# A change to a kernel

A Trainium2 kernel in raw Bass. Each change is traced through the code before it is run; then its result is given, and at the end why.

## The inputs

The reference program's inputs, by name, type and shape:

~~~text
x: float32 [8, 2048, 64]
adj: int32 [2048, 2048]
L0_gnn_W_w: float32 [64, 64]
L0_gnn_W_b: float32 [64]
L0_gnn_a: float32 [128, 2048]
L1_gnn_Wh: float32 [4, 64, 64]
L1_gnn_bh: float32 [4, 64]
L1_gnn_Wo: float32 [64, 256]
L1_gnn_bo: float32 [64]
L1_gnn_gamma: float32 [64]
L1_gnn_beta: float32 [64]
~~~

## The kernel

This version passes the check below. Parts that the changes do not touch are left out, as marked.

~~~python
from contextlib import ExitStack, contextmanager
import concourse.bass as bass
from concourse import mybir
ALU = mybir.AluOpType
ACT = mybir.ActivationFunctionType
AX = mybir.AxisListType
F32 = mybir.dt.float32
F16 = mybir.dt.float16
BF16 = mybir.dt.bfloat16
I32 = mybir.dt.int32
U32 = mybir.dt.uint32
P = 128
B, N, D = 8, 2048, 64
H = 4
NT = N // P
BD = B * D
BANK = 512
SCALE = 32768.0
MASKED_SCORE = 1e16
EPS = 1e-5
LAYER1 = B * H
INSTANCES = LAYER1 + B
OPERAND_DMAS = 6
G = 4
UNITS = B * NT // G
FINISH_STEPS = 42
FLUSH = 5
LOG_SCALE = 10.397207708399179
OWN = 3 * BANK
HALF = NT // 2 * D
def build(nc, x, adj, w0, b0, a, wh, bh, wo, bo, gamma, beta, out):
    ctx = ExitStack()
    with ctx:
        def sb(name, shape, dt):
            return ctx.enter_context(nc.sbuf_tensor(name, shape, dt))
        def dram(name, shape, dt):
            return nc.dram_tensor(name, shape, dt, kind="Internal").ap()
        made = {}
        def sem(name):
            if name not in made:
                made[name] = ctx.enter_context(nc.semaphore(name))
            return made[name]
        hT_d = dram("hT_d", [INSTANCES * P, N], F16)
        h_d = dram("h_d", [P, INSTANCES, NT * P], F16)
        z_d = dram("z_d", [P, LAYER1, NT * P], F16)
        mask = sb("mask", [P, NT * N], BF16)
        xs = sb("xs", [P, B * NT * D], F32)
        x_btc = xs[:, :].rearrange("p (b t c) -> p b t c", b=B, t=NT)
        ident = sb("ident", [P, P], F32)
        ident16 = sb("ident16", [P, P], BF16)
        ident_h = sb("ident_h", [P, P], F16)
# ... lines 52 to 64 left out
        scores = sb("scores", [P, 2, N], F32)
        probs = sb("probs", [P, 2, N], F32)
        probsT = sb("probsT", [P, 2, 2, 4, BANK], F16)
        probsT_hi, probsT_lo = probsT[:, 0], probsT[:, 1]
        mask_slot = sb("mask_slot", [P, 2, N], BF16)
        outs = sb("outs", [P, 2, NT * D], F32)
        scratch = sb("scratch", [P, NT * D], F32)
        z_parts = scratch[:, :].bitcast(F16)
        neg_max0 = sb("neg_max0", [P, 2], F32)
        neg_max = sb("neg_max", [P, 2], F32)
        row_sum = sb("row_sum", [P, 2, NT], F32)
        row_inv = sb("row_inv", [P, 2, NT], F32)
# ... lines 77 to 89 left out
        high = probs[:, :, :].rearrange("p u n -> p (u n)").bitcast(BF16).rearrange("p (u n w) -> p u n w", u=2, w=2)[:, :, :, 1]
        highT = probsT[:, 0].rearrange("p u k n -> p u (k n)").bitcast(BF16)
        lowT = probsT[:, 1].rearrange("p u k n -> p u (k n)")
        low = mask_slot[:, :, :].bitcast(F16)
        shifted_max = sb("shifted_max", [P, 2], F32)
        ps = ctx.enter_context(nc.psum_tensor("ps", [P, 8, BANK], F32))
        block = ctx.enter_context(nc.Block())
        def pair(ap):
            return ap.rearrange("p (b c) -> p b c", c=D)
        def attention(first, last, eng, step, peeled=2):
            def apart(instance, parity, tiles, fresh):
                for t in tiles:
                    def tile(lag, t=t):
                        if t >= lag:
                            return parity, t - lag
                        return None if fresh else (1 - parity, NT + t - lag)
                    step((instance - LAYER1) * NT + t, t % 2, instance, t, parity, tile)
            def head(instance, parity, fresh=False):
                apart(instance, parity, range(2), fresh)
            def body(instance, parity, fresh=False):
                apart(instance, parity, range(2, peeled), fresh)
                with strided(eng, peeled, NT, 2) as t:
                    for u in range(2):
                        step((instance - LAYER1) * NT + t + u, u, instance, t + u, parity, lambda lag: (parity, t + u - lag))
            head(first, 0, True)
            body(first, 0, True)
            head(first + 1, 1)
            with strided(eng, first, last - 2, 2) as i:
                for k in range(2):
                    body(i + k + 1, 1 - k)
                    head(i + k + 2, k)
            body(last - 1, 1)
            for t in range(NT, NT + 3):
                step((last - 1 - LAYER1) * NT + t, t % 2, last - 1, None, 1, lambda lag: (1, t - lag) if t - lag < NT else None)
        def unrolled(eng, step):
            def run(i, p, fresh=False):
                for t in range(NT):
                    def back(lag, t=t):
                        if t >= lag:
                            return i, p, t - lag
                        return None if fresh else (i - 1, 1 - p, NT + t - lag)
                    step(i * NT + t, i, t, p, back)
            run(0, 0, True)
            with eng.Fori(0, LAYER1 // 2 - 1) as r:
                run(r * 2 + 1, 1)
                run(r * 2 + 2, 0)
            run(LAYER1 - 1, 1)
            for t in range(NT, NT + FLUSH):
                step((LAYER1 - 1) * NT + t, LAYER1, t, 0, lambda lag: (LAYER1 - 1, 1, t - lag) if t - lag < NT else None)
        @contextmanager
        def strided(eng, first, end, by):
            with eng.Fori(first // by, end // by) as i:
                yield i * by
        def col(ap, i, w=1):
            return ap[:, i * w:(i + 1) * w] if isinstance(i, int) else ap[:, bass.ts(i, w)]
        def gate(eng, name):
            eng.sem_inc(sem(f"{name}_gate"), 1)
        def since(eng, s, n):
            if not (isinstance(n, int) and n <= 0):
                eng.wait_ge(s, n)
        def stage16(buffer, u, at, n):
            return buffer[:, u, at // 2:(at + n) // 2].bitcast(F16)
        def x_parts(u):
            return stage16(scores, u, 0, G * P).rearrange("p (s k c) -> p s k c", s=G, k=2)
        def xT_parts(u):
            return stage16(scores, u, G * P, G * P)
        def z_in(u):
            return stage16(scores, u, 0, H * G * P)
        def zT_parts(u):
            return stage16(scores, u, H * G * P // 2 * 2, H * G * P)
        def h_parts(u):
            return stage16(probs, u, 0, H * G * P)
        def hT_parts(u):
            return stage16(probs, u, H * G * P, H * G * P)
        def banks16(bank, n):
            return ps[:, bank:bank + n, :].rearrange("p a n -> p (a n)").bitcast(F16)
        def outs_free(eng, instance):
            since(eng, sem("outs_taken"), instance - 1)
        def units(eng, step):
            step(0, 0)
            step(1, 1)
            with strided(eng, 2, UNITS - 2, 2) as k:
                for u in range(2):
                    step(k + u, u)
            step(UNITS - 2, 0)
            step(UNITS - 1, 1)
        def within(k):
            return not isinstance(k, int) or 0 <= k < UNITS
        ones16 = k_both[:, 1, 0:P]
        TURN_BANK = (4, 5, 6, 5)
        def high_bank(half):
            return ps[:, 4 + half, :].bitcast(BF16)
        def turns(g, u):
            return (g - u) * 8 + 16
        def out_slot(tt):
            return ps[:, 6 + tt // 4 % 2, tt % 4 * D:(tt % 4 + 1) * D]
        def value_sum(u):
            return scores[:, u, N // 2:N]
        def value_parts(u):
            return outs[:, u, :].bitcast(F16)
        def products(u):
            return ps[:, 2 + 2 * u:4 + 2 * u, :].rearrange("p a n -> p (a n)").rearrange("p (s h d) -> p s h d", s=G, h=H)
        def by_tiles(parts, part):
            return parts.rearrange("p (h s k d) -> p s h k d", h=H, s=G, k=2)[:, :, :, part, :]
        def tile_part(u, part):
            return h_parts(u)[:, 0:G * P].rearrange("p (s k d) -> p s k d", s=G, k=2)[:, :, part, :]
        def stores(k, u):
            return (k - u) * 8
        def half_x1(c):
            return col(xs, c, HALF)
        def half_out(b, half):
            return out[b].rearrange("(p t) c -> p (t c)", t=NT)[:, half * HALF:(half + 1) * HALF]
# ... lines 202 to 208 left out
            def grid(ap):
                return ap.rearrange("p (t c) -> p t c", c=D)
            def over_features(ap):
                return ap.rearrange("p (t o) -> p t o", o=1).to_broadcast([P, NT // 2, D])
            def row(k):
                return rows[:, k:k + 1, :].to_broadcast([P, NT // 2, D])
# ... lines 215 to 220 left out
            def signal(what, instruction, n):
                instruction.then_inc(sem(f"{name}_{what}"), 1)
                eng.wait_ge(sem(f"{name}_{what}"), n)
                gate(eng, name)
# ... lines 225 to 256 left out
                eng.sem_inc(sem("outs_taken"), 1)
# ... lines 258 to 261 left out
        def _(sp):
# ... lines 263 to 274 left out
            def load_adj(t, u):
                sp.dma_start(adj_slot[:, u, :],
                             adj.rearrange("(p t) m -> p (t m)", t=NT)[:, bass.ts(t, N)]).then_inc(sem(f"adj_loaded{u}"), 16)
# ... lines 278 to 303 left out
            def load_part(i, parity, k):
                s = sem(f"operands{parity}")
                if k == 5:
                    sp.dma_start(v_parts[:, parity, :], h_d[:, i, :] if isinstance(i, int) else h_d[:, bass.ds(i, 1), :]).then_inc(s, 16)
                    return
                to, half, part, rows_ = ((q_head, 0, 0, D), (q_tail, 0, 1, D), (k_both, 0, 0, P), (q_head, 1, 0, D), (q_tail, 1, 1, D))[k]
                at = i * P + part * D
                sp.dma_start(to[half * D:half * D + rows_, parity, :],
                             hT_d[at:at + rows_, :] if isinstance(i, int) else hT_d[bass.ds(at, rows_), :]).then_inc(s, 16)
            for i in range(2):
                for k in range(OPERAND_DMAS):
                    load_part(i, i, k)
            def step(g, u, instance, t, parity, tile):
                if t is None:
                    return
                if not (isinstance(g, int) and g == 0):
                    sp.wait_ge(sem("l2_masked1"), g)
                    gate(sp, "sp")
                sp.dma_start(mask_slot[:, 1 - u, :], col(mask, (t + 1) % NT, N)).then_inc(sem(f"mask_staged{1 - u}"), 16)
                k = t - 2 if isinstance(t, int) else OPERAND_DMAS
                if 0 <= k < OPERAND_DMAS and more(instance):
                    if k == 0:
                        sp.wait_ge(sem("l2_weighed"), (instance - LAYER1) * NT)
                        gate(sp, "sp")
                    load_part(instance + 1, 1 - parity, k)
            def more(instance):
                return not isinstance(instance, int) or instance not in (0, LAYER1 - 1, LAYER1, INSTANCES - 1)
            def store_z(i):
                sp.wait_ge(sem("outs_taken"), i + 1)
                gate(sp, "sp")
                sp.dma_start(z_d[:, i, :] if isinstance(i, int) else z_d[:, bass.ds(i, 1), :], z_parts).then_inc(sem("z_stored"), 16)
            def layer1_step(g, i, t, p, back):
                if t == 3 and not isinstance(i, int):
                    sp.wait_ge(sem("weighed"), i * NT)
                    gate(sp, "sp")
                    for k in range(OPERAND_DMAS):
                        load_part(i + 1, 1 - p, k)
                if t == 5 and not (isinstance(i, int) and i == 0):
                    store_z(i - 1)
                if back(2):
                    sp.wait_ge(sem("low_head"), g - 1)
                    gate(sp, "sp")
                    sp.wait_ge(sem("low_rest"), g - 1)
                    gate(sp, "sp")
                    since(sp, sem("weighed"), g - 3)
                    gate(sp, "sp")
                    sp.dma_start_transpose(lowT[:, t % 2, :].rearrange("p (c q) -> p c q", q=P), low[:, t % 2, :]).then_inc(sem(f"low_turned{t % 2}"), 16)
            unrolled(sp, layer1_step)
            store_z(LAYER1 - 1)
            sp.wait_ge(sem("z_stored"), 16 * LAYER1)
            def load_z(b, j):
                sp.dma_start(z_in(j % 2).rearrange("p (h n) -> p h n", h=H),
                             z_d[:, b * H:(b + 1) * H, j * G * P:(j + 1) * G * P] if isinstance(b, int) else
                             z_d[:, bass.ts(b, H), j * G * P:(j + 1) * G * P]).then_inc(sem(f"z_in{j % 2}"), 16)
            load_z(0, 0)
            load_z(0, 1)
            def serve_units(b, last):
                for j in range(NT // G):
                    u = j % 2
                    k = b * (NT // G) + j
                    if not (last and j >= 2):
                        sp.wait_ge(sem("p2_zT"), k + 1)
                        load_z(b + j // 2, (j + 2) % (NT // G))
                    sp.wait_ge(sem("p2_lo"), k + 1)
                    sp.dma_start(h_d[:, LAYER1 + b, j * G * P:(j + 1) * G * P] if isinstance(b, int) else
                                 h_d[:, bass.ds(b + LAYER1, 1), j * G * P:(j + 1) * G * P],
                                 h_parts(u)[:, 0:G * P]).then_inc(sem(f"h2_stored{u}"), 16)
                    sp.wait_ge(sem("p2_hT"), k + 1)
                    sp.dma_start(hT_d[(LAYER1 + b) * P:(LAYER1 + b + 1) * P, j * G * P:(j + 1) * G * P] if isinstance(b, int) else
                                 hT_d[bass.ts(b + LAYER1, P), j * G * P:(j + 1) * G * P],
                                 hT_parts(u)[:, 0:G * P]).then_inc(sem(f"h2T_stored{u}"), 16)
# ... lines 375 to 390 left out
        def _(pool):
# ... lines 392 to 416 left out
            def part_step(k, u):
# ... lines 418 to 422 left out
                gate(pool, "pool")
                pool.tensor_tensor(x_parts(u)[:, :, 1, :], x1, x_parts(u)[:, :, 0, :], ALU.subtract).then_inc(sem("x1_lo"), 1)
            def value_step(k, u):
                pool.wait_ge(sem("p1_value"), k + 1)
                gate(pool, "pool")
                since(pool, sem(f"h_stored{u}"), stores(k, u))
                gate(pool, "pool")
                v = value_sum(u).rearrange("p (s h d) -> p s h d", s=G, h=H)
                pool.tensor_copy(by_tiles(value_parts(u), 0), v).then_inc(sem("p1_value_hi"), 1)
                pool.wait_ge(sem("p1_value_hi"), k + 1)
                gate(pool, "pool")
                pool.tensor_tensor(by_tiles(value_parts(u), 1), v, by_tiles(value_parts(u), 0), ALU.subtract).then_inc(sem("p1_value_lo"), 1)
            def p1_step(k, u):
                part_step(k, u)
                if within(k - 2):
                    value_step(k - 2, u)
            units(pool, p1_step)
            value_step(UNITS - 2, 0)
            value_step(UNITS - 1, 1)
            def split_z(i, p, k):
                n = i * 4 + k + 1
                z = outs[:, p, k * 4 * D:(k + 1) * 4 * D].rearrange("p (t d) -> p t d", t=4)
                parts = z_parts.rearrange("p (t k d) -> p t k d", t=NT, k=2)[:, k * 4:(k + 1) * 4]
                inverses = row_inv[:, p, k * 4:(k + 1) * 4].rearrange("p (t o) -> p t o", o=1).to_broadcast([P, 4, D])
                pool.wait_ge(sem("z_leaky"), n)
                gate(pool, "pool")
                pool.wait_ge(sem("inverse"), n)
                gate(pool, "pool")
                pool.tensor_tensor(z, z, inverses, ALU.mult).then_inc(sem("z_scaled"), 1)
                pool.wait_ge(sem("z_scaled"), n)
                gate(pool, "pool")
                if k == 0:
                    since(pool, sem("z_stored"), i * 16)
                    gate(pool, "pool")
                pool.tensor_copy(parts[:, :, 0, :], z).then_inc(sem("z_hi"), 1)
                pool.wait_ge(sem("z_hi"), n)
                gate(pool, "pool")
                pool.tensor_tensor(parts[:, :, 1, :], z, parts[:, :, 0, :], ALU.subtract).then_inc(sem("outs_taken" if k == 3 else "z_lo"), 1)
            def layer1_step(g, i, t, p, back):
                u = 1 - t % 2
                if back(1):
                    pool.wait_ge(sem("exp_done"), g)
                    gate(pool, "pool")
                    if back(3):
                        pool.wait_ge(sem(f"low_turned{u}"), turns(g - 3, u))
                        gate(pool, "pool")
                    pool.tensor_tensor(low[:, u, N - OWN:N], probs[:, u, N - OWN:N], high[:, u, N - OWN:N], ALU.subtract).then_inc(sem("low_rest"), 1)
                if back(5) and back(5)[2] % 4 == 3:
                    split_z(back(5)[0], back(5)[1], back(5)[2] // 4)
            unrolled(pool, layer1_step)
            def half_batch(b, u, half):
                c = 2 * b + half
                pool.wait_ge(sem("l2_out_copied"), b * NT + (half + 1) * (NT // 2))
                pool.wait_ge(sem("l2_inverse"), b * NT + (half + 1) * (NT // 2))
                gate(pool, "pool")
                finish(pool, c, u, half, "f")
                pool.dma_start(half_out(b, half), half_x1(c)).then_inc(sem("out_stored"), 16)
            pool.wait_ge(sem("z_stored"), 16 * LAYER1)
            with strided(pool, 0, B - 2, 2) as b:
                for u in range(2):
                    for half in range(2):
# ... lines 484 to 492 left out
        def _(pe):
# ... lines 494 to 575 left out
            def step(g, u, instance, t, parity, tile):
                def half(c):
                    since(pe, sem(f"l2_masked{c}"), g)
                    for q in range(2):
                        o = ps[:, 2 * c + q, :]
                        w = slice((2 * c + q) * BANK, (2 * c + q + 1) * BANK)
                        k = col(k_both[:, parity], t, P)
                        pe.matmul(o, k, q_head[:, parity, w], start=True, stop=False)
                        last = pe.matmul(o, k, q_tail[:, parity, w], start=False, stop=True)
                    last.then_inc(sem(f"l2_scores{c}"), 1)
                new, old = tile(1), tile(2)
                def turn(q, slot):
                    for j in range(4):
                        c = 4 * q + j
                        last = pe.matmul(ps[:, TURN_BANK[q], j * P:(j + 1) * P], probs[:, slot, c * P:(c + 1) * P], ident[:, :],
                                         start=(j == 0), stop=(j == 3), is_transpose=True, skip_group_check=True)
                    last.then_inc(sem(f"l2_turned{q}"), 1)
                def weigh(q, lag):
                    pe.wait_ge(sem(f"l2_part_lo{q}"), g - lag + 1)
                    slot, held = (u - lag) % 2, tile(lag)[0]
                    for j in range(4):
                        c = 4 * q + j
                        w, v, v_tail = slice(j * P, (j + 1) * P), slice(c * P, c * P + D), slice(c * P + D, (c + 1) * P)
                        hi, lo = probsT_hi[:, slot, q, w], probsT_lo[:, slot, q, w]
                        pe.matmul(ps[:, 7, 0:D], hi, v_parts[:, held, v], start=(c == 0), stop=False)
                        pe.matmul(ps[:, 7, 0:D], hi, v_parts[:, held, v_tail], start=False, stop=False)
                        last = pe.matmul(ps[:, 7, 0:D], lo, v_parts[:, held, v], start=False, stop=(c == NT - 1))
                    return last
                if t is not None:
                    if isinstance(t, int) and t == 0:
                        pe.wait_ge(sem(f"operands{parity}"), (instance - parity) * (8 * OPERAND_DMAS) + 16 * OPERAND_DMAS)
                    half(0)
                if old:
                    pe.wait_ge(sem("l2_part_lo1"), g - 1)
                    turn(3, u)
                if t is not None:
                    half(1)
                if new:
                    pe.wait_ge(sem("l2_exp_done"), g)
                    since(pe, sem("l2_part_lo0"), g - 1)
                    turn(0, 1 - u)
                if tile(3):
                    weigh(2, 3)
                    weigh(3, 3).then_inc(sem("l2_weighed"), 1)
                if new:
                    since(pe, sem("l2_part_lo3"), g - 1)
                    turn(1, 1 - u)
                    since(pe, sem("l2_part_lo2"), g - 1)
                    turn(2, 1 - u)
                if old:
                    since(pe, sem("l2_out_copied"), g - 2)
                    weigh(0, 2)
                    weigh(1, 2)
            def layer1_step(g, i, t, p, back):
                u = t % 2
                live = t < NT
                turning = back(2)
                if live and t == 0:
                    pe.wait_ge(sem(f"operands{p}"), (i - p) * (8 * OPERAND_DMAS) + 16 * OPERAND_DMAS)
                if back(4):
                    old, held, tt = back(4)
                    pe.wait_ge(sem(f"low_turned{u}"), turns(g - 4, u))
                    for c in range(NT):
                        added = pe.matmul(out_slot(tt), lowT[:, u, c * P:(c + 1) * P], v_parts[:, held, c * P:c * P + D],
                                          start=False, stop=(c == NT - 1))
                    added.then_inc(sem("weighed"), 1)
                if live:
                    since(pe, sem("masked0"), g)
                    since(pe, sem("masked1"), g)
                    for b in range(4):
                        rows_ = slice(b % 2 * D, (b % 2 + 1) * D)
                        pe.matmul(ps[:, b, :], q_head[rows_, p, t * P:(t + 1) * P], q_tail[rows_, p, b * BANK:(b + 1) * BANK], start=True, stop=False)
                for half in range(2):
                    if live:
                        for b in (2 * half, 2 * half + 1):
                            scored = pe.matmul(ps[:, b, :], k_both[:, p, t * P:(t + 1) * P], q_head[:, p, b * BANK:(b + 1) * BANK],
                                               start=False, stop=True)
                        scored.then_inc(sem(f"scores{half}"), 1)
                    if turning:
                        if half == 0:
                            pe.wait_ge(sem("exp_done"), g - 1)
                        since(pe, sem(f"high_copied{half}"), g - 2)
                        for j in range(8):
                            key = (8 * half + j) * P
                            flipped = pe.transpose(high_bank(half)[:, j * P:(j + 1) * P], high[:, u, key:key + P], ident16[:, :])
                        flipped.then_inc(sem(f"turned{half}"), 1)
                if back(3):
                    old, held, tt = back(3)
                    if tt % 4 == 0:
                        since(pe, sem("out_copied"), old * 4 + tt // 4 - 1)
                    for c in range(NT):
                        if c % 8 == 0:
                            pe.wait_ge(sem(f"high_copied{c // 8}"), g - 2)
                        w = highT[:, 1 - u, c * P:(c + 1) * P]
                        pe.matmul(out_slot(tt), w, v_parts[:, held, c * P:c * P + D], start=(c == 0), stop=False)
                        added = pe.matmul(out_slot(tt), w, v_parts[:, held, c * P + D:(c + 1) * P], start=False, stop=False)
                    added.then_inc(sem("high_weighed"), 1)
            unrolled(pe, layer1_step)
            def turn_z(k, u):
                pe.wait_ge(sem(f"z_in{u}"), (k - u) * 8 + 16)
                since(pe, sem("p2_zT_a"), k - 1)
                since(pe, sem("p2_zT_b"), k - 1)
                for c in range(H * G):
                    last = pe.transpose(banks16(2 * u, 2)[:, c * P:(c + 1) * P], z_in(u)[:, c * P:(c + 1) * P], ident_h[:, :])
                last.then_inc(sem("p2_zT"), 1)
            def turn_h2(k, u):
                pe.wait_ge(sem("p2_lo"), k + 1)
                since(pe, sem("p2_hT"), k - 1)
                for s in range(G):
                    last = pe.transpose(banks16(6 + u, 1)[:, s * P:(s + 1) * P], h_parts(u)[:, s * P:(s + 1) * P], ident_h[:, :])
                last.then_inc(sem("p2_turned"), 1)
            def p2_step(k, u):
                pe.wait_ge(sem("p2_zT_a"), k + 1)
                pe.wait_ge(sem("p2_zT_b"), k + 1)
                since(pe, sem("p2_lo"), k - 1)
                for s in range(G):
                    for h in range(H):
                        for part in range(2):
                            last = pe.matmul(ps[:, 4 + u, s * D:(s + 1) * D], zT_parts(u)[:, (h * G + s) * P:(h * G + s + 1) * P],
                                             w16[:, 1, part, h * D:(h + 1) * D],
                                             start=(h == 0 and part == 0), stop=(h == H - 1 and part == 1))
                last.then_inc(sem("p2_h"), 1)
                if within(k + 1):
                    turn_z(k + 1, 1 - u)
                if within(k - 1):
                    turn_h2(k - 1, 1 - u)
# ... lines 702 to 706 left out
        def _(act):
# ... lines 708 to 744 left out
            def step(g, u, instance, t, parity, tile):
                if isinstance(t, int) and t == 2:
                    outs_free(act, instance)
                if tile(1):
                    old, tt = tile(1)
                    act.wait_ge(sem("l2_masked1"), g)
                    since(act, sem("l2_turned3"), g - 2)
                    act.activation(probs[:, 1 - u, :], scores[:, 1 - u, :], ACT.Exp, bias=neg_max[:, 1 - u:2 - u], scale=-1.0,
                                   accum_out=col(row_sum[:, old], tt)).then_inc(sem("l2_exp_done"), 1)
                def head(q, slot, n):
                    act.wait_ge(sem(f"l2_turned{q}"), n)
                    act.activation(probsT_hi[:, slot, q, :], ps[:, TURN_BANK[q], :], ACT.Copy, scale=SCALE).then_inc(sem(f"l2_part_hi{q}"), 1)
                if tile(2):
                    head(3, u, g - 1)
                if tile(1):
                    head(0, 1 - u, g)
                if tile(3):
                    old, tt = tile(3)
                    act.wait_ge(sem("l2_weighed"), g - 2)
                    act.activation(col(outs[:, old], tt, D), ps[:, 7, 0:D], ACT.Copy, scale=1.0 / SCALE).then_inc(sem("l2_out_copied"), 1)
                if tile(1):
                    head(1, 1 - u, g)
                    head(2, 1 - u, g)
            def layer1_step(g, i, t, p, back):
                u = t % 2
                if back(1):
                    old, held, tt = back(1)
                    act.wait_ge(sem("max_shifted"), g)
                    since(act, sem("turned1"), g - 2)
                    since(act, sem("low_rest"), g - 2)
                    since(act, sem("low_head"), g - 2)
                    act.activation(probs[:, 1 - u, :], scores[:, 1 - u, :], ACT.Exp, bias=shifted_max[:, 1 - u:2 - u], scale=-1.0,
                                   accum_out=row_sum[:, held, tt:tt + 1]).then_inc(sem("exp_done"), 1)
                if back(4) and back(4)[2] % 4 == 3:
                    old, held, tt = back(4)
                    k = tt // 4
                    act.wait_ge(sem("weighed"), g - 3)
                    act.copy(outs[:, held, k * 4 * D:(k + 1) * 4 * D], ps[:, 6 + k % 2, 0:4 * D]).then_inc(sem("out_copied"), 1)
                if back(2):
                    since(act, sem("high_weighed"), g - 3)
                    act.wait_ge(sem("turned1"), g - 1)
                    act.copy(highT[:, u, N // 2:N], high_bank(1)).then_inc(sem("high_copied1"), 1)
            unrolled(act, layer1_step)
            def copy_zT(k, u):
                act.wait_ge(sem("p2_zT"), k + 1)
                since(act, sem("p2_h"), k - 1)
                act.copy(zT_parts(u)[:, 0:2 * G * P], banks16(2 * u, 1)).then_inc(sem("p2_zT_a"), 1)
            def p2_step(k, u):
                act.wait_ge(sem("p2_h"), k + 1)
                since(act, sem("p2_turned"), k - 1)
                since(act, sem(f"h2_stored{u}"), stores(k, u))
                act.copy(tile_part(u, 0), ps[:, 4 + u, 0:G * D].rearrange("p (s d) -> p s d", s=G)).then_inc(sem("p2_hi"), 1)
                if within(k + 1):
                    copy_zT(k + 1, 1 - u)
                if within(k - 1):
                    copy_h2T(k - 1, 1 - u)
            def copy_h2T(k, u):
                act.wait_ge(sem("p2_turned"), k + 1)
                since(act, sem(f"h2T_stored{u}"), stores(k, u))
                act.copy(hT_parts(u)[:, 0:G * P], banks16(6 + u, 1)[:, 0:G * P]).then_inc(sem("p2_hT"), 1)
            copy_zT(0, 0)
            units(act, p2_step)
            copy_h2T(UNITS - 1, 1)
            attention(LAYER1, INSTANCES, act, step, 4)
        @block.vector
        def _(dve):
# ... lines 811 to 845 left out
            def over(ap):
                return ap.rearrange("p (b o) -> p b o", o=1).to_broadcast([P, B, D])
# ... lines 848 to 911 left out
            def step(g, u, instance, t, parity, tile):
                def masked(c):
                    dve.wait_ge(sem(f"l2_scores{c}"), g + 1)
                    if c == 1:
                        dve.wait_ge(sem("l2_masked0"), g + 1)
                    w = slice(c * 2 * BANK, (c + 1) * 2 * BANK)
                    if c == 0:
                        dve.wait_ge(sem(f"mask_staged{u}"), (g - u) * 8 + 16)
                        since(dve, sem("l2_exp_done"), g - 1)
                    gate(dve, "dve")
                    start = 3.0e38 if c == 0 else neg_max0[:, u:u + 1]
                    dve.tensor_tensor_reduce(scores[:, u, w], ps[:, 2 * c:2 * c + 2, :].rearrange("p a n -> p (a n)"), mask_slot[:, u, w],
                                             -1.0, start, ALU.add, ALU.min,
                                             (neg_max0 if c == 0 else neg_max)[:, u:u + 1]).then_inc(sem(f"l2_masked{c}"), 1)
                def remainder(q, slot, n):
                    dve.wait_ge(sem(f"l2_part_hi{q}"), n)
                    dve.scalar_tensor_tensor(probsT_lo[:, slot, q, :], ps[:, TURN_BANK[q], :], SCALE, probsT_hi[:, slot, q, :],
                                             ALU.mult, ALU.subtract).then_inc(sem(f"l2_part_lo{q}"), 1)
                if t is not None:
                    masked(0)
                if tile(2):
                    remainder(3, u, g - 1)
                if t is not None:
                    masked(1)
                if tile(1):
                    for q in range(3):
                        remainder(q, 1 - u, g)
                if isinstance(t, int) and t == 1:
                    outs_free(dve, instance)
                if tile(1):
                    new, tt = tile(1)
                    dve.wait_ge(sem("l2_exp_done"), g)
                    dve.reciprocal(col(row_inv[:, new], tt), col(row_sum[:, new], tt)).then_inc(sem("l2_inverse"), 1)
            def layer1_step(g, i, t, p, back):
                u = t % 2
                if back(2):
                    dve.wait_ge(sem("turned0"), g - 1)
                    since(dve, sem("high_weighed"), g - 3)
                    dve.tensor_copy(highT[:, u, 0:N // 2], high_bank(0)).then_inc(sem("high_copied0"), 1)
                for c in range(2):
                    if t < NT:
                        dve.wait_ge(sem(f"scores{c}"), g + 1)
                        if c == 0:
                            since(dve, sem("exp_done"), g - 1)
                        else:
                            dve.wait_ge(sem("masked0"), g + 1)
                        gate(dve, "dve")
                        w = slice(c * 2 * BANK, (c + 1) * 2 * BANK)
                        start = 3.0e38 if c == 0 else neg_max0[:, u:u + 1]
                        dve.tensor_tensor_reduce(scores[:, u, w], ps[:, 2 * c:2 * c + 2, :].rearrange("p a n -> p (a n)"),
                                                 mask[:, t * N + c * 2 * BANK:t * N + (c + 1) * 2 * BANK], -1.0, start, ALU.add, ALU.min,
                                                 (neg_max0 if c == 0 else neg_max)[:, u:u + 1]).then_inc(sem(f"masked{c}"), 1)
                if back(5) and back(5)[2] % 4 == 3:
                    old, held, tt = back(5)
                    k = tt // 4
                    dve.wait_ge(sem("out_copied"), old * 4 + k + 1)
                    four = outs[:, held, k * 4 * D:(k + 1) * 4 * D]
                    dve.scalar_tensor_tensor(four, four, 0.2, four, ALU.mult, ALU.max).then_inc(sem("z_leaky"), 1)
                if t < NT:
                    dve.wait_ge(sem("masked1"), g + 1)
                    dve.tensor_scalar(shifted_max[:, u:u + 1], neg_max[:, u:u + 1], LOG_SCALE, None, ALU.add).then_inc(sem("max_shifted"), 1)
                if back(1):
                    dve.wait_ge(sem("exp_done"), g)
                    if back(3):
                        dve.wait_ge(sem(f"low_turned{1 - u}"), turns(g - 3, 1 - u))
                    dve.tensor_tensor(low[:, 1 - u, 0:N - OWN], probs[:, 1 - u, 0:N - OWN], high[:, 1 - u, 0:N - OWN],
                                      ALU.subtract).then_inc(sem("low_head"), 1)
                if back(2):
                    old, held, tt = back(2)
                    if tt % 4 == 3:
                        dve.reciprocal(row_inv[:, held, tt - 3:tt + 1], row_sum[:, held, tt - 3:tt + 1]).then_inc(sem("inverse"), 1)
            dve.wait_ge(sem("mask_ready"), NT)
            unrolled(dve, layer1_step)
            def copy_zT(k, u):
                dve.wait_ge(sem("p2_zT"), k + 1)
                since(dve, sem("p2_h"), k - 1)
                dve.tensor_copy(zT_parts(u)[:, 2 * G * P:4 * G * P], banks16(2 * u + 1, 1)).then_inc(sem("p2_zT_b"), 1)
            def p2_step(k, u):
                dve.wait_ge(sem("p2_hi"), k + 1)
                dve.tensor_tensor(tile_part(u, 1), ps[:, 4 + u, 0:G * D].rearrange("p (s d) -> p s d", s=G), tile_part(u, 0),
                                  ALU.subtract).then_inc(sem("p2_lo"), 1)
                if within(k + 1):
                    copy_zT(k + 1, 1 - u)
            copy_zT(0, 0)
            units(dve, p2_step)
            attention(LAYER1, INSTANCES, dve, step)
            dve.wait_ge(sem("l2_out_copied"), B * NT)
# ... lines 999 to 1001 left out
_INS = ['x', 'adj', 'L0_gnn_W_w', 'L0_gnn_W_b', 'L0_gnn_a', 'L1_gnn_Wh', 'L1_gnn_bh', 'L1_gnn_Wo', 'L1_gnn_bo',
        'L1_gnn_gamma', 'L1_gnn_beta']
def kernel(**inputs):
# ... lines 1005 to 1010 left out
    for name in _INS:
        v = _np.ascontiguousarray(inputs[name])
        arrays[f"in_{name}"] = v
        args.append(nc.dram_tensor(f"in_{name}", v.shape, _mybir.dt.from_np(v.dtype), kind="ExternalInput").ap())
    args.append(nc.dram_tensor("out_0", (B, N, D), F32, kind="ExternalOutput").ap())
# ... lines 1016 to 1019 left out
~~~

## The check

Each version is built for the chip and then run in the instruction-level simulator with its race detector on. The run must end, and the outputs must be finite and agree with the reference within bounds. A version can fail by a data race, a semaphore race, a deadlock, NaN or inf, wrong values, a read of memory that it has not written, or a refusal by the build. The simulator fills memory that was never written with NaN and refuses most reads of bytes that still belong to an earlier tile. The race detector takes semaphore waits and drains, with what follows from them, as order. Queue order serves between TensorE's matmuls and transposes, except in the row-tile case below; on another engine it does not order a compute instruction's write after an earlier compute instruction's read, whatever the distance. It also counts as data races, when nothing orders them, two engines on one PSUM bank and 32-partition quadrant, reads included; two matmuls from different row tiles of one tiling mode into one bank and quadrant; and two Pool instructions in which different Q7 cores both read or both write the same 16 partitions, the cores being counted from each operand's start partition. A wait on an engine's compute instruction covers its earlier compute instructions. Most reads of SBUF or PSUM bytes last written under another tensor's name are refused, padding included.

## Change 1, to the kernel above

~~~diff
--- before.py
+++ after.py
@@ -26,7 +26,6 @@
 FINISH_STEPS = 42
 FLUSH = 5
 LOG_SCALE = 10.397207708399179
-OWN = 3 * BANK
 HALF = NT // 2 * D
 def build(nc, x, adj, w0, b0, a, wh, bh, wo, bo, gamma, beta, out):
     ctx = ExitStack()
@@ -42,7 +41,7 @@
             return made[name]
         hT_d = dram("hT_d", [INSTANCES * P, N], F16)
         h_d = dram("h_d", [P, INSTANCES, NT * P], F16)
-        z_d = dram("z_d", [P, LAYER1, NT * P], F16)
+        z_d = dram("z_d", [P, LAYER1, NT * D], F32)
         mask = sb("mask", [P, NT * N], BF16)
         xs = sb("xs", [P, B * NT * D], F32)
         x_btc = xs[:, :].rearrange("p (b t c) -> p b t c", b=B, t=NT)
@@ -69,7 +68,6 @@
         mask_slot = sb("mask_slot", [P, 2, N], BF16)
         outs = sb("outs", [P, 2, NT * D], F32)
         scratch = sb("scratch", [P, NT * D], F32)
-        z_parts = scratch[:, :].bitcast(F16)
         neg_max0 = sb("neg_max0", [P, 2], F32)
         neg_max = sb("neg_max", [P, 2], F32)
         row_sum = sb("row_sum", [P, 2, NT], F32)
@@ -130,9 +128,11 @@
                         return None if fresh else (i - 1, 1 - p, NT + t - lag)
                     step(i * NT + t, i, t, p, back)
             run(0, 0, True)
-            with eng.Fori(0, LAYER1 // 2 - 1) as r:
-                run(r * 2 + 1, 1)
-                run(r * 2 + 2, 0)
+            run(1, 1)
+            run(2, 0)
+            with nc.Fori(0, LAYER1 // 2 - 2, engines=(eng.engine,), hint_back_edge=True) as r:
+                run(r * 2 + 3, 1)
+                run(r * 2 + 4, 0)
             run(LAYER1 - 1, 1)
             for t in range(NT, NT + FLUSH):
                 step((LAYER1 - 1) * NT + t, LAYER1, t, 0, lambda lag: (LAYER1 - 1, 1, t - lag) if t - lag < NT else None)
@@ -154,7 +154,13 @@
         def xT_parts(u):
             return stage16(scores, u, G * P, G * P)
         def z_in(u):
+            return outs[:, u, :]
+        def z_split(u, part):
+            return stage16(scores, u, 0, H * G * P).rearrange("p (c k d) -> p c k d", k=2, d=D)[:, :, part, :]
+        def z_parts(u):
             return stage16(scores, u, 0, H * G * P)
+        def z_columns(u):
+            return z_in(u).rearrange("p (c d) -> p c d", d=D)
         def zT_parts(u):
             return stage16(scores, u, H * G * P // 2 * 2, H * G * P)
         def h_parts(u):
@@ -328,33 +334,39 @@
                     load_part(instance + 1, 1 - parity, k)
             def more(instance):
                 return not isinstance(instance, int) or instance not in (0, LAYER1 - 1, LAYER1, INSTANCES - 1)
-            def store_z(i):
-                sp.wait_ge(sem("outs_taken"), i + 1)
+            def store_z(i, p):
+                sp.wait_ge(sem("out_copied"), i * 4 + 4)
                 gate(sp, "sp")
-                sp.dma_start(z_d[:, i, :] if isinstance(i, int) else z_d[:, bass.ds(i, 1), :], z_parts).then_inc(sem("z_stored"), 16)
+                sp.dma_start(z_d[:, i, :] if isinstance(i, int) else z_d[:, bass.ds(i, 1), :], outs[:, p, :]).then_inc(sem(f"z_stored{p}"), 16)
             def layer1_step(g, i, t, p, back):
-                if t == 3 and not isinstance(i, int):
-                    sp.wait_ge(sem("weighed"), i * NT)
-                    gate(sp, "sp")
-                    for k in range(OPERAND_DMAS):
-                        load_part(i + 1, 1 - p, k)
-                if t == 5 and not (isinstance(i, int) and i == 0):
-                    store_z(i - 1)
-                if back(2):
-                    sp.wait_ge(sem("low_head"), g - 1)
-                    gate(sp, "sp")
-                    sp.wait_ge(sem("low_rest"), g - 1)
-                    gate(sp, "sp")
-                    since(sp, sem("weighed"), g - 3)
-                    gate(sp, "sp")
-                    sp.dma_start_transpose(lowT[:, t % 2, :].rearrange("p (c q) -> p c q", q=P), low[:, t % 2, :]).then_inc(sem(f"low_turned{t % 2}"), 16)
+                u = t % 2
+                for half in range(2):
+                    if back(2):
+                        sp.wait_ge(sem(f"low{half}"), g - 1)
+                        gate(sp, "sp")
+                        if half == 0:
+                            since(sp, sem("weighed"), g - 3)
+                            gate(sp, "sp")
+                        w = slice(half * N // 2, (half + 1) * N // 2)
+                        sp.dma_start_transpose(lowT[:, u, w].rearrange("p (c q) -> p c q", q=P), low[:, u, w]).then_inc(sem(f"low_turned{half}{u}"), 16)
+                k = t - 3
+                if 0 <= k < OPERAND_DMAS and not (isinstance(i, int) and i in (0, LAYER1 - 1, LAYER1)):
+                    if k == 0:
+                        sp.wait_ge(sem("high_weighed"), i * NT)
+                        gate(sp, "sp")
+                        sp.wait_ge(sem("weighed"), i * NT)
+                        gate(sp, "sp")
+                    load_part(i + 1, 1 - p, k)
+                if t == 10 and not (isinstance(i, int) and i == 0):
+                    store_z(i - 1, 1 - p)
             unrolled(sp, layer1_step)
-            store_z(LAYER1 - 1)
-            sp.wait_ge(sem("z_stored"), 16 * LAYER1)
+            store_z(LAYER1 - 1, 1)
+            for u in range(2):
+                sp.wait_ge(sem(f"z_stored{u}"), 8 * LAYER1)
             def load_z(b, j):
                 sp.dma_start(z_in(j % 2).rearrange("p (h n) -> p h n", h=H),
-                             z_d[:, b * H:(b + 1) * H, j * G * P:(j + 1) * G * P] if isinstance(b, int) else
-                             z_d[:, bass.ts(b, H), j * G * P:(j + 1) * G * P]).then_inc(sem(f"z_in{j % 2}"), 16)
+                             z_d[:, b * H:(b + 1) * H, j * G * D:(j + 1) * G * D] if isinstance(b, int) else
+                             z_d[:, bass.ts(b, H), j * G * D:(j + 1) * G * D]).then_inc(sem(f"z_in{j % 2}"), 16)
             load_z(0, 0)
             load_z(0, 1)
             def serve_units(b, last):
@@ -362,7 +374,7 @@
                     u = j % 2
                     k = b * (NT // G) + j
                     if not (last and j >= 2):
-                        sp.wait_ge(sem("p2_zT"), k + 1)
+                        sp.wait_ge(sem("p2_zlo"), k + 1)
                         load_z(b + j // 2, (j + 2) % (NT // G))
                     sp.wait_ge(sem("p2_lo"), k + 1)
                     sp.dma_start(h_d[:, LAYER1 + b, j * G * P:(j + 1) * G * P] if isinstance(b, int) else
@@ -439,37 +451,23 @@
             units(pool, p1_step)
             value_step(UNITS - 2, 0)
             value_step(UNITS - 1, 1)
-            def split_z(i, p, k):
-                n = i * 4 + k + 1
-                z = outs[:, p, k * 4 * D:(k + 1) * 4 * D].rearrange("p (t d) -> p t d", t=4)
-                parts = z_parts.rearrange("p (t k d) -> p t k d", t=NT, k=2)[:, k * 4:(k + 1) * 4]
-                inverses = row_inv[:, p, k * 4:(k + 1) * 4].rearrange("p (t o) -> p t o", o=1).to_broadcast([P, 4, D])
-                pool.wait_ge(sem("z_leaky"), n)
-                gate(pool, "pool")
-                pool.wait_ge(sem("inverse"), n)
-                gate(pool, "pool")
-                pool.tensor_tensor(z, z, inverses, ALU.mult).then_inc(sem("z_scaled"), 1)
-                pool.wait_ge(sem("z_scaled"), n)
-                gate(pool, "pool")
-                if k == 0:
-                    since(pool, sem("z_stored"), i * 16)
-                    gate(pool, "pool")
-                pool.tensor_copy(parts[:, :, 0, :], z).then_inc(sem("z_hi"), 1)
-                pool.wait_ge(sem("z_hi"), n)
-                gate(pool, "pool")
-                pool.tensor_tensor(parts[:, :, 1, :], z, parts[:, :, 0, :], ALU.subtract).then_inc(sem("outs_taken" if k == 3 else "z_lo"), 1)
             def layer1_step(g, i, t, p, back):
                 u = 1 - t % 2
                 if back(1):
                     pool.wait_ge(sem("exp_done"), g)
                     gate(pool, "pool")
-                    if back(3):
-                        pool.wait_ge(sem(f"low_turned{u}"), turns(g - 3, u))
-                        gate(pool, "pool")
-                    pool.tensor_tensor(low[:, u, N - OWN:N], probs[:, u, N - OWN:N], high[:, u, N - OWN:N], ALU.subtract).then_inc(sem("low_rest"), 1)
-                if back(5) and back(5)[2] % 4 == 3:
-                    split_z(back(5)[0], back(5)[1], back(5)[2] // 4)
+                    for half in range(2):
+                        if back(3):
+                            pool.wait_ge(sem(f"low_turned{half}{u}"), turns(g - 3, u))
+                            gate(pool, "pool")
+                        w = slice(half * N // 2, (half + 1) * N // 2)
+                        pool.tensor_tensor(low[:, u, w], probs[:, u, w], high[:, u, w], ALU.subtract).then_inc(sem(f"low{half}"), 1)
             unrolled(pool, layer1_step)
+            def p2_step(k, u):
+                pool.wait_ge(sem("p2_zhi"), k + 1)
+                gate(pool, "pool")
+                pool.tensor_tensor(z_split(u, 1), z_columns(u), z_split(u, 0), ALU.subtract).then_inc(sem("p2_zlo"), 1)
+            units(pool, p2_step)
             def half_batch(b, u, half):
                 c = 2 * b + half
                 pool.wait_ge(sem("l2_out_copied"), b * NT + (half + 1) * (NT // 2))
@@ -477,7 +475,6 @@
                 gate(pool, "pool")
                 finish(pool, c, u, half, "f")
                 pool.dma_start(half_out(b, half), half_x1(c)).then_inc(sem("out_stored"), 16)
-            pool.wait_ge(sem("z_stored"), 16 * LAYER1)
             with strided(pool, 0, B - 2, 2) as b:
                 for u in range(2):
                     for half in range(2):
@@ -634,8 +631,9 @@
                     pe.wait_ge(sem(f"operands{p}"), (i - p) * (8 * OPERAND_DMAS) + 16 * OPERAND_DMAS)
                 if back(4):
                     old, held, tt = back(4)
-                    pe.wait_ge(sem(f"low_turned{u}"), turns(g - 4, u))
                     for c in range(NT):
+                        if c % 8 == 0:
+                            pe.wait_ge(sem(f"low_turned{c // 8}{u}"), turns(g - 4, u))
                         added = pe.matmul(out_slot(tt), lowT[:, u, c * P:(c + 1) * P], v_parts[:, held, c * P:c * P + D],
                                           start=False, stop=(c == NT - 1))
                     added.then_inc(sem("weighed"), 1)
@@ -672,11 +670,11 @@
                     added.then_inc(sem("high_weighed"), 1)
             unrolled(pe, layer1_step)
             def turn_z(k, u):
-                pe.wait_ge(sem(f"z_in{u}"), (k - u) * 8 + 16)
+                pe.wait_ge(sem("p2_zlo"), k + 1)
                 since(pe, sem("p2_zT_a"), k - 1)
                 since(pe, sem("p2_zT_b"), k - 1)
                 for c in range(H * G):
-                    last = pe.transpose(banks16(2 * u, 2)[:, c * P:(c + 1) * P], z_in(u)[:, c * P:(c + 1) * P], ident_h[:, :])
+                    last = pe.transpose(banks16(2 * u, 2)[:, c * P:(c + 1) * P], z_parts(u)[:, c * P:(c + 1) * P], ident_h[:, :])
                 last.then_inc(sem("p2_zT"), 1)
             def turn_h2(k, u):
                 pe.wait_ge(sem("p2_lo"), k + 1)
@@ -771,15 +769,9 @@
                     old, held, tt = back(1)
                     act.wait_ge(sem("max_shifted"), g)
                     since(act, sem("turned1"), g - 2)
-                    since(act, sem("low_rest"), g - 2)
-                    since(act, sem("low_head"), g - 2)
+                    since(act, sem("low1"), g - 2)
                     act.activation(probs[:, 1 - u, :], scores[:, 1 - u, :], ACT.Exp, bias=shifted_max[:, 1 - u:2 - u], scale=-1.0,
                                    accum_out=row_sum[:, held, tt:tt + 1]).then_inc(sem("exp_done"), 1)
-                if back(4) and back(4)[2] % 4 == 3:
-                    old, held, tt = back(4)
-                    k = tt // 4
-                    act.wait_ge(sem("weighed"), g - 3)
-                    act.copy(outs[:, held, k * 4 * D:(k + 1) * 4 * D], ps[:, 6 + k % 2, 0:4 * D]).then_inc(sem("out_copied"), 1)
                 if back(2):
                     since(act, sem("high_weighed"), g - 3)
                     act.wait_ge(sem("turned1"), g - 1)
@@ -798,11 +790,19 @@
                     copy_zT(k + 1, 1 - u)
                 if within(k - 1):
                     copy_h2T(k - 1, 1 - u)
+                if within(k + 2):
+                    head_z(k + 2, u)
             def copy_h2T(k, u):
                 act.wait_ge(sem("p2_turned"), k + 1)
                 since(act, sem(f"h2T_stored{u}"), stores(k, u))
                 act.copy(hT_parts(u)[:, 0:G * P], banks16(6 + u, 1)[:, 0:G * P]).then_inc(sem("p2_hT"), 1)
+            def head_z(k, u):
+                act.wait_ge(sem("p2_leaky"), k + 1)
+                since(act, sem("p2_zT"), k - 1)
+                act.copy(z_split(u, 0), z_columns(u)).then_inc(sem("p2_zhi"), 1)
+            head_z(0, 0)
             copy_zT(0, 0)
+            head_z(1, 1)
             units(act, p2_step)
             copy_h2T(UNITS - 1, 1)
             attention(LAYER1, INSTANCES, act, step, 4)
@@ -944,10 +944,6 @@
                     dve.reciprocal(col(row_inv[:, new], tt), col(row_sum[:, new], tt)).then_inc(sem("l2_inverse"), 1)
             def layer1_step(g, i, t, p, back):
                 u = t % 2
-                if back(2):
-                    dve.wait_ge(sem("turned0"), g - 1)
-                    since(dve, sem("high_weighed"), g - 3)
-                    dve.tensor_copy(highT[:, u, 0:N // 2], high_bank(0)).then_inc(sem("high_copied0"), 1)
                 for c in range(2):
                     if t < NT:
                         dve.wait_ge(sem(f"scores{c}"), g + 1)
@@ -961,25 +957,28 @@
                         dve.tensor_tensor_reduce(scores[:, u, w], ps[:, 2 * c:2 * c + 2, :].rearrange("p a n -> p (a n)"),
                                                  mask[:, t * N + c * 2 * BANK:t * N + (c + 1) * 2 * BANK], -1.0, start, ALU.add, ALU.min,
                                                  (neg_max0 if c == 0 else neg_max)[:, u:u + 1]).then_inc(sem(f"masked{c}"), 1)
-                if back(5) and back(5)[2] % 4 == 3:
-                    old, held, tt = back(5)
-                    k = tt // 4
-                    dve.wait_ge(sem("out_copied"), old * 4 + k + 1)
-                    four = outs[:, held, k * 4 * D:(k + 1) * 4 * D]
-                    dve.scalar_tensor_tensor(four, four, 0.2, four, ALU.mult, ALU.max).then_inc(sem("z_leaky"), 1)
                 if t < NT:
                     dve.wait_ge(sem("masked1"), g + 1)
                     dve.tensor_scalar(shifted_max[:, u:u + 1], neg_max[:, u:u + 1], LOG_SCALE, None, ALU.add).then_inc(sem("max_shifted"), 1)
-                if back(1):
-                    dve.wait_ge(sem("exp_done"), g)
-                    if back(3):
-                        dve.wait_ge(sem(f"low_turned{1 - u}"), turns(g - 3, 1 - u))
-                    dve.tensor_tensor(low[:, 1 - u, 0:N - OWN], probs[:, 1 - u, 0:N - OWN], high[:, 1 - u, 0:N - OWN],
-                                      ALU.subtract).then_inc(sem("low_head"), 1)
                 if back(2):
+                    dve.wait_ge(sem("turned0"), g - 1)
+                    since(dve, sem("high_weighed"), g - 3)
+                    dve.tensor_copy(highT[:, u, 0:N // 2], high_bank(0)).then_inc(sem("high_copied0"), 1)
                     old, held, tt = back(2)
                     if tt % 4 == 3:
+                        dve.wait_ge(sem("exp_done"), g - 1)
                         dve.reciprocal(row_inv[:, held, tt - 3:tt + 1], row_sum[:, held, tt - 3:tt + 1]).then_inc(sem("inverse"), 1)
+                if back(4) and back(4)[2] % 4 == 3:
+                    old, held, tt = back(4)
+                    k = tt // 4
+                    dve.wait_ge(sem("weighed"), g - 3)
+                    dve.wait_ge(sem("inverse"), old * 4 + k + 1)
+                    if k == 0:
+                        since(dve, sem(f"z_stored{held}"), (old - held) * 8)
+                    dve.tensor_tensor(outs[:, held, k * 4 * D:(k + 1) * 4 * D].rearrange("p (t d) -> p t d", d=D),
+                                      ps[:, 6 + k % 2, 0:4 * D].rearrange("p (t d) -> p t d", d=D),
+                                      row_inv[:, held, k * 4:(k + 1) * 4].rearrange("p (t o) -> p t o", o=1).to_broadcast([P, 4, D]),
+                                      ALU.mult).then_inc(sem("out_copied"), 1)
             dve.wait_ge(sem("mask_ready"), NT)
             unrolled(dve, layer1_step)
             def copy_zT(k, u):
@@ -992,6 +991,13 @@
                                   ALU.subtract).then_inc(sem("p2_lo"), 1)
                 if within(k + 1):
                     copy_zT(k + 1, 1 - u)
+                if within(k + 2):
+                    leaky_z(k + 2, u)
+            def leaky_z(k, u):
+                dve.wait_ge(sem(f"z_in{u}"), (k - u) * 8 + 16)
+                dve.scalar_tensor_tensor(z_in(u), z_in(u), 0.2, z_in(u), ALU.mult, ALU.max).then_inc(sem("p2_leaky"), 1)
+            leaky_z(0, 0)
+            leaky_z(1, 1)
             copy_zT(0, 0)
             units(dve, p2_step)
             attention(LAYER1, INSTANCES, dve, step)
~~~

### Trace

1. The hunks, in order.
- `OWN` is removed. `z_d` becomes `[P, LAYER1, NT * D]` F32. The `z_parts` view of `scratch` goes.
- `unrolled` peels instances 1 and 2 and loops with `nc.Fori(0, 14, ..., hint_back_edge=True)`.
- `z_in(u)` becomes `outs[:, u, :]`. `z_split`, `z_parts(u)` and `z_columns` are new; the first two lie in `scores[u, 0:1024]`.
- SP: `store_z` waits on `out_copied` and stores `outs[:, p, :]` under `z_stored{p}`. The transpose is split in two halves under `low_turned{half}{u}`. Operand loads are spread over t = 3..8. `load_z` is resized, and its refills wait on `p2_zlo`.
- Pool: `split_z` is deleted, with `z_leaky`, `z_scaled`, `z_hi`, `z_lo` and its `outs_taken` increments. Pool does both halves of `low`, under `low0` and `low1`. A new `p2_step` produces `p2_zlo`. The final `z_stored` wait goes.
- PE: `low_turned` waits are per half; `turn_z` waits `p2_zlo`.
- ACT: the exp waits `low1`; the copy out of banks 6/7 goes; `head_z` is added.
- DVE: the `highT` copy moves to the end of the step, leaky and `low_head` go, a scaled copy out of banks 6/7 is added, and `leaky_z` is added.

2. Instance cover in `unrolled`. r runs 0..13, giving 3,4 up to 29,30; with 0, 1, 2 and 31 peeled, all 32 run once. Loads of `i + 1` are skipped for i = 0, 31 and 32, so instances 2..31 are loaded, as the old t == 3 block did. How `nc.Fori` takes its arguments is the builder's matter, and the Trainium skill does not say.

3. Is `low` safe with two halves? At step g Pool writes tile g-1, slot u = 1 - t%2, after `turns(g - 3, u)` = (g-3-u)*8+16. For g = 4, u = 1 this is 16, which is tile 1's transpose. SP at step g waits `low{half}` >= g-1 (tile g-2) and `weighed` >= g-3 (tile g-4, the last reader of that `lowT` slot). PE waits both halves of tile g-4 before `weighed`, so no two transposes on one semaphore are outstanding. All transposes leave SP, so they form a single stream; the Trainium skill (DMA: Bandwidth & Descriptors) reports corruption only between two streams. This holds.

4. Does the exp overwrite `probs` too early? Tile g-1 replaces tile g-3. `turned1` >= g-2 covers PE's reads, and `low1` >= g-2 covers Pool's two reads, `low0` being earlier on Pool. The DVE reader is gone, so dropping `low_head` loses nothing.

5. The new DVE evacuation: `in0` is PSUM fp32, `in1` an SBUF broadcast, the output SBUF fp32. That is one PSUM tensor input, as the Trainium skill (PSUM) requires. At `back(4)` with tt = 3 it waits `weighed` >= g-3, which is tile g-4. PE reopens that bank for group n only after `out_copied` >= n-1, which is group n-2. The neighbouring group uses the other bank.

6. Is `row_inv[held]` rewritten before its reader two instances earlier is done? The reciprocal at t = 5 of instance i follows PE's wait at t = 3 for `out_copied` >= 4i-1. PE's scores of t = 4 come after that wait, and DVE waits those scores. Every read of instance i-2 is ordered. `outs[held]` is guarded by `z_stored{held}` >= (old - held)*8: instance 2 waits 16, store 0 of parity 0.

7. Does the later `highT` copy close a cycle? At step g PE needs `masked` >= g and `high_copied0` >= g-2, both from DVE step g-1. DVE step g needs `turned0` >= g-1 from PE step g, and `weighed` >= g-3 from the start of PE step g. ACT's exp for tile g-1 needs `max_shifted` >= g, issued in DVE step g-1 before its copy. No cycle appears in layer 1.

8. End of layer 1: each parity makes 16 stores of 16, which is 256 = 8*32, and SP's wait is met. `load_z` then writes `outs` after the stores that read it. A slice is 4 by 256 floats, which fills 1024.

9. Phase 2: `leaky_z` waits `z_in{u}`, `head_z` waits `p2_leaky`, Pool waits `p2_zhi`, PE waits `p2_zlo`. The block c = h*4+s holds hi and lo in 64 columns each, the layout `zT_parts` and `w16` used before. `head_z(k)` rewrites its slot after `p2_zT` >= k-1, so unit k-2 is transposed. `z_split` ends at word 1024, where `zT_parts` begins.

10. Can phase 2 wait on itself? DVE step k ends on load k+2. SP issues it at iteration k, after `p2_hT` >= k from ACT's `copy_h2T(k - 1)`. That stands before `head_z(k + 2)` in ACT step k. PE's `turn_h2(k - 1)` follows `turn_z(k + 1)`, which needs `p2_zlo` >= k+2, fed by `head_z(k + 1)` of the previous ACT step. The chain advances.

11. The waits that went with `split_z`: who now raises `outs_taken`? The deleted line was `.then_inc(sem("outs_taken" if k == 3 else "z_lo"), 1)`, once per layer-1 instance, 32 in all. Its old consumer in `store_z` now uses `out_copied`. The other consumer is untouched: `outs_free` does `since(eng, sem("outs_taken"), instance - 1)`.

12. Run it. `attention(LAYER1, INSTANCES, dve, step)` begins with `head(first, 0, True)`, instance = 32 as a Python int, t = 0 then 1. At t == 1 DVE reaches `outs_free(dve, 32)`, a wait for `outs_taken` >= 31. On ACT, peeled = 4, so `body` reaches t == 2 and `outs_free(act, 32)`, again >= 31. In the old version split_z had brought the count to 32, satisfying instances 32 and 33, and one per layer-2 instance served the later ones. The constants agree with that supply.

13. What remains? The only printed increment is `eng.sem_inc(sem("outs_taken"), 1)` in the partly left-out region of `finish`. Pool calls `finish(pool, ...)` after `l2_out_copied` >= b*NT + 8, so the first call needs 8. At that point DVE is held at t == 1 of the first instance. ACT emits `l2_out_copied` only at `tile(3)`, past its own wait at t == 2. So no call of `finish` can begin, and the count stays at 0 against 31. No hunk edits `outs_free` or adds an increment. The passing version's counts leave no room for another source: 31 extra would have made the guard vacuous.

14. Consequence: DVE stops before `reciprocal` of tile 0 and sends no more `l2_masked`. ACT, PE, SP and Pool then run out of inputs.

15. Weighing: layer 1 and phase 2 trace as ordered, and no race is found before layer 2. The orphaned `outs_taken` wait is met on every schedule. The forecast is that the run stops at the first layer-2 instance, DVE and ACT waiting for 31 on a semaphore that nothing can raise. The residual doubt lies in the `nc.Fori` form.

Verdict before the run: it deadlocks (chance of passing: 3 in 100).

### Result

The version deadlocked.

~~~text
DeadlockException: Deadlock detected!
simulate(): machine quiescent with 5 timeline(s) still parked — deadlock:
  Core 0: PL waits for ACT, ACT waits for PL.
  The program has branches, so an instruction said to be still to come may never run.
  Core 0: PL is stuck at I-2775 (EventSemaphore, just before kernel.py:253): l2_out_copied (Sem160) is 0 and must be >= 8. ACT I-16301 (Activation, kernel.py:762) would add 1, but comes 10 instructions after I-16283, where ACT is stuck; 23 more instructions would add to it.
  Core 0: ACT is stuck at I-16283 (EventSemaphore, just before kernel.py:750): outs_taken (Sem166) is 0 and must be >= 31. PL I-3150 (EventSemaphore, just before kernel.py:238) would add 1, but comes 212 instructions after I-2775, where PL is stuck; 2 more instructions would add to it.
  Core 0: DVE is stuck at I-19023 (EventSemaphore, just before kernel.py:944): outs_taken (Sem166) is 0 and must be >= 31. PL I-3150 (EventSemaphore, just before kernel.py:238) would add 1, but comes 212 instructions after I-2775, where PL is stuck; 2 more instructions would add to it.
  Core 0: PE is stuck at I-13128 (EventSemaphore, just before kernel.py:587): l2_exp_done (Sem201) is 1 and must be >= 2. ACT I-16284 (Activation, kernel.py:750) would add 1, but comes 1 instruction after I-16283, where ACT is stuck; 22 more instructions would add to it.
  ... the rest is left out
~~~

## Trying a fix

Steps 11 to 13 found this fault: ACT and DVE park on outs_taken, 0 against 31, which was split_z's supply. PL's own wait, l2_out_copied 0 against 8, sits before its increment. Count layer-2 releases alone in outs_free: instances 32 and 33 need none, 34 needs one.

~~~diff
--- before.py
+++ after.py
@@ -171,5 +171,5 @@
             return ps[:, bank:bank + n, :].rearrange("p a n -> p (a n)").bitcast(F16)
         def outs_free(eng, instance):
-            since(eng, sem("outs_taken"), instance - 1)
+            since(eng, sem("outs_taken"), instance - LAYER1 - 1)
         def units(eng, step):
             step(0, 0)
~~~

The bounds for 32 and 33 become -1 and 0, which since skips; 34 to 39 ask for 1 to 6, what the old constants left after layer 1's 32. The first overwrite of outs stays ordered after phase 2's Pool reads through p2_zlo, p2_zT and ACT's copy_zT wait. DVE's row_inv reads are ordered through out_copied, the stores and z_in. The main risk is a fault in layer 2 or unprinted lines that the deadlock hid. Chance of passing: 86 in 100.

The patched version passed the check.

The run confirms that the rebased threshold ends the deadlock and that the whole changed kernel passes the check; the patched version was not run on a chip. The patch cures the fault and gives up no part of the change: it keeps the guard on `outs` and adds no wait. That layer-2 releases come one per instance rests on left-out lines of `finish`. One sentence of the try needs a correction: `since` skips the bound for instance 33 only on DVE. On ACT that instance comes from the loop in `attention` and is no Python int, so a wait for at least 0 is issued, and it is met at once.

## Why change 1 failed

A wait for at least a count can end only if enough increments can still come before it. In the earlier kernel the 32 layer-1 increments met 31 for instance 32 and 32 for instance 33. Change 1 deletes those increments with `split_z` and leaves the thresholds in `outs_free` as they were.

By the code, a chip would hang too: these are real semaphore waits, and the Trainium skill (Debugging Trainium Hangs) lists unsatisfiable waits as a cause. No run on a chip was made.

The trace in hindsight. The forecast was right, and by the true cause. Step 11 decided it by asking who still raises `outs_taken`; steps 12 and 13 gave 31 against 0 and the hold of Pool, ACT and DVE, which the message confirms, the value 8 included. Step 14 is wrong about ACT: it did not run out of inputs after DVE stopped, since its own `outs_taken` wait held it, as step 13 says. Step 12's "one per layer-2 instance" and step 13's "31 extra would have made the guard vacuous" rest on left-out lines of `finish`. The run reached layer 2, so `nc.Fori` built and ran and the orders of steps 7 and 10 did not deadlock. The patched version, differing only in the repair line, settles for the simulator the races of steps 3 to 6, 8 and 9.

To carry over. When a change deletes a block that increments a semaphore, list every remaining wait on that semaphore, including those in helpers such as `outs_free` used by a later phase, and recompute each threshold from the increments that are left.
